# Halving the tile group of the load, layernorm and transpose pipeline, with the weight-split steps moved to match

A Trainium2 kernel in raw Bass, reviewed for correctness before it was run.

## The reference

~~~python
import numpy as np
import jax
import jax.numpy as jnp
def _softmax(x, axis=-1):
    return jax.nn.softmax(x, axis=axis)
def _gelu(x):
    return jax.nn.gelu(x, approximate=True)
def _silu(x):
    return jax.nn.silu(x)
def _sigmoid(x):
    return jax.nn.sigmoid(x)
def _layernorm(x, axis=-1, eps=1e-05):
    m = jnp.mean(x, axis=axis, keepdims=True)
    v = jnp.var(x, axis=axis, keepdims=True)
    return (x - m) / jnp.sqrt(v + eps)
def _scatter_add(tgt, idx, src, axis=0):
    return tgt.at[idx].add(src)
def _segment_sum(src, seg, n):
    return jax.ops.segment_sum(src, seg, n)
kernel_name = 'mk_prb_d1_jaxref_r8_73d949'
def setup_inputs(seed: int=0):
    np.random.seed(seed)
    _w = jnp.asarray
    def _L0_attn_setup():
        import jax, jax.numpy as jnp
        import numpy as np
        from math import sqrt
        ROPE_BASE = 6000.0
        def _rope_tables(seq_len, rope_dim, dtype):
            inv_freq = 1.0 / ROPE_BASE ** (jnp.arange(0, rope_dim, 2, dtype=jnp.float32) / rope_dim)
            t = jnp.arange(seq_len, dtype=jnp.float32)
            freqs = jnp.outer(t, inv_freq)
            emb = jnp.concatenate([freqs, freqs], axis=-1)
            return (jnp.cos(emb).astype(dtype), jnp.sin(emb).astype(dtype))
        def _rotate_half(x):
            x1, x2 = jnp.split(x, 2, axis=-1)
            return jnp.concatenate([-x2, x1], axis=-1)
        key = jax.random.key(seed)
        k1, k2, k3 = jax.random.split(key, 3)
        B, S, D = (2, 256, 128)
        H, DK = (16, 64)
        x = jax.random.normal(k1, (B, S, D), dtype=jnp.float32)
        W_qkv = jax.random.normal(k2, (3, H, DK, D), dtype=jnp.float32) * 0.02
        W_o = jax.random.normal(k3, (D, H * DK), dtype=jnp.float32) * 0.02
        return {'x': x, 'W_qkv': W_qkv, 'W_o': W_o}
    _L0_attn_in = _L0_attn_setup()
    def _L0_ffn_setup():
        import jax, jax.numpy as jnp
        import numpy as np
        TOP_K = 2
        key = jax.random.key(seed)
        ks = jax.random.split(key, 5)
        B, T, D, F, E = (2, 256, 128, 512, 8)
        x = jax.random.normal(ks[0], (B, T, D), dtype=jnp.float32)
        router_w = jax.random.normal(ks[1], (D, E + 1), dtype=jnp.float32) * 0.02
        router_b = jax.random.normal(ks[2], (E + 1,), dtype=jnp.float32) * 0.02
        w1 = jax.random.normal(ks[3], (E, D, F), dtype=jnp.float32) * 0.02
        w2 = jax.random.normal(ks[4], (E, F, D), dtype=jnp.float32) * 0.02
        return {'x': x, 'router_w': router_w, 'router_b': router_b, 'w1': w1, 'w2': w2}
    _L0_ffn_in = _L0_ffn_setup()
    _d = {'L0_attn_x': _L0_attn_in['x'], 'L0_attn_W_qkv': _L0_attn_in['W_qkv'], 'L0_attn_W_o': _L0_attn_in['W_o'], 'L0_ffn_router_w': _L0_ffn_in['router_w'], 'L0_ffn_router_b': _L0_ffn_in['router_b'], 'L0_ffn_w1': _L0_ffn_in['w1'], 'L0_ffn_w2': _L0_ffn_in['w2']}
    _x0 = _d['L0_attn_x']
    _d['L0_attn_x'] = jax.random.normal(jax.random.fold_in(jax.random.key(seed), 1), (32, 256, 128), dtype=_x0.dtype)
    del _x0
    return _d
def reference(L0_attn_x, L0_attn_W_qkv, L0_attn_W_o, L0_ffn_router_w, L0_ffn_router_b, L0_ffn_w1, L0_ffn_w2):
    def _L0_attn_ref(x, W_qkv, W_o):
        import jax, jax.numpy as jnp
        import numpy as np
        from math import sqrt
        ROPE_BASE = 6000.0
        def _rope_tables(seq_len, rope_dim, dtype):
            inv_freq = 1.0 / ROPE_BASE ** (jnp.arange(0, rope_dim, 2, dtype=jnp.float32) / rope_dim)
            t = jnp.arange(seq_len, dtype=jnp.float32)
            freqs = jnp.outer(t, inv_freq)
            emb = jnp.concatenate([freqs, freqs], axis=-1)
            return (jnp.cos(emb).astype(dtype), jnp.sin(emb).astype(dtype))
        def _rotate_half(x):
            x1, x2 = jnp.split(x, 2, axis=-1)
            return jnp.concatenate([-x2, x1], axis=-1)
        B, S, D = x.shape
        _, H, DK, _ = W_qkv.shape
        rope_dim = DK // 2
        qkv = jnp.einsum('bsm,qhdm->bqhsd', x, W_qkv)
        cos, sin = _rope_tables(S, rope_dim, x.dtype)
        qk = qkv[:, :2, :, :, :rope_dim]
        qk_rot = qk * cos + _rotate_half(qk) * sin
        qkv = qkv.at[:, :2, :, :, :rope_dim].set(qk_rot)
        Q, K, V = (qkv[:, 0], qkv[:, 1], qkv[:, 2])
        scores = jnp.einsum('bhqd,bhkd->bhqk', Q, K)
        causal = jnp.triu(jnp.ones((S, S), dtype=bool), k=1)
        scores = jnp.where(causal, -jnp.inf, scores) / sqrt(DK)
        attn = jax.nn.softmax(scores, axis=-1)
        out = jnp.einsum('bhqk,bhkd->bhqd', attn, V)
        out = out.transpose(0, 2, 1, 3).reshape(B, S, H * DK)
        return jnp.einsum('bsh,dh->bsd', out, W_o)
    def _L0_ffn_ref(x, router_w, router_b, w1, w2):
        import jax, jax.numpy as jnp
        import numpy as np
        TOP_K = 2
        E = w1.shape[0]
        logits = x @ router_w + router_b
        probs = jax.nn.softmax(logits, axis=-1)
        top_v, top_i = jax.lax.top_k(probs, TOP_K)
        gates = jnp.sum(jax.nn.one_hot(top_i, E + 1, dtype=x.dtype) * top_v[..., None], axis=-2)
        h = jax.nn.gelu(jnp.einsum('btd,edf->ebtf', x, w1), approximate=False)
        y = jnp.einsum('ebtf,efd->ebtd', h, w2)
        out = jnp.einsum('bte,ebtd->btd', gates[..., :E], y) + gates[..., E:] * x
        return out
    x = L0_attn_x
    xn = _layernorm(x, axis=-1)
    x = x + _L0_attn_ref(xn, L0_attn_W_qkv, L0_attn_W_o) + _L0_ffn_ref(xn, L0_ffn_router_w, L0_ffn_router_b, L0_ffn_w1, L0_ffn_w2)
    return x
_drawn_inputs = setup_inputs
def setup_inputs(seed=0):
    import zlib
    import numpy as np
    out = dict(_drawn_inputs(seed))
    spreads = {}
    factors = {'L0_ffn_router_b': 4.64,
     'L0_ffn_w1': 5.693,
     'L0_ffn_w2': 5.602,
     'L0_attn_W_qkv': 2.808,
     'L0_attn_W_o': 2.831}
    for name, (base, spread) in spreads.items():
        noise = np.random.default_rng([zlib.crc32(name.encode()), seed]).standard_normal(out[name].shape)
        drawn = base * np.exp(spread * noise) if base else spread * noise
        out[name] = jnp.asarray(drawn.astype(out[name].dtype))
    for name, factor in factors.items():
        out[name] = (out[name] * factor).astype(out[name].dtype)
    return out
~~~

## The kernel before

This version passed the check below.

Parts that the change does not touch are left out, as marked.

~~~python
from contextlib import ExitStack
import concourse.bass as bass
from concourse import mybir
F32 = mybir.dt.float32
F16 = mybir.dt.float16
I16 = mybir.dt.int16
I32 = mybir.dt.int32
ALU = mybir.AluOpType
ACT = mybir.ActivationFunctionType
AX = mybir.AxisListType
P = 128
B, SEQ, D = 32, 256, 128
H, DK = 16, 64
ROPE = DK // 2
E, F = 8, 512
NT = B * SEQ // P
TPS = SEQ // P
GRP = 4
NG = H // GRP
FB = F // P
TOP = 2
MID = B // 2
PER = NT // MID
EARLY = 4
ET = 2 * P
MAX_T = NT * P // ET
TILES = TOP * NT * P // ET + E
SPARE = P
ROWS = SPARE + TILES * ET
BODY = 4
BITS = E.bit_length() - 1
BACKS = 4
LC = 16
NL = NT // LC
LQ = LC // 4
W_SCALE = 64.0
UNSCALE = 1.0 / W_SCALE
EPS = 1e-5
MASKED = 3.0e38
PW = P + 2 * P
PROLOGUE = [("rest", 0), ("rest", 1), ("rope", 0), ("rope", 1), ("rest", 2), ("rest", 3), ("rope", 2), ("rope", 3),
            ("v_low", 0), ("v_low", 1)]
PAIRS = H // 2
OPENERS = ((0, "rope", 0), (0, "rest", 0), (1, "rope", 1), (1, "rest", 1), (2, "v_high", 0), (2, "rest", 2),
           (3, "rope", 2), (3, "v_high", 1), (4, "rope", 3), (4, "rest", 3))
USUAL = ((0, "rope", 1), (0, "rest", 2), (1, "rope", 2), (1, "rest", 3), (2, "rope", 3), (2, "v_high", 0),
         (4, "v_high", 1))
AHEAD = ((5, "rest", 0), (6, "rope", 0), (7, "rest", 1))
OUTPUT_OF = {0: (5, 1), 1: (3, 2)}
LAST_OUTPUT = 6
VALUES = ((6, "v_low", 0), (7, "v_low", 1))
PJ_BANKS = 2
ROPES = 4
STACKED = 16
LO_HI = ((1, 0), (0, 1), (0, 0))
MIX_AT = 3
EARLY_AT = ((), (0, 1), (2, 3), (), (), (), (), ())
T_LAG, PV_LAG, OUT_LAG, INV_LAG, SPLIT_LAG, BACK_LAG = 1, 2, 2, 3, 4, 2
DVE_TURNED = (2, 4, 6, 8)
QUAD = 4
OUTPUTS = 3
SUMS = 2 * QUAD
OPENING, FORMER, TURN, REOPEN, LATTER, FINAL = range(6)
FILLS = (OPENING, REOPEN)
def plan(b):
    nearer, further = b + 1 < B, b + 2 < B and b != MID - 1
    opening = b in (0, MID)
    steps = [(p, kind, j, b + 2) for p, kind, j in AHEAD if further]
    steps += [(p, kind, j, b if kind == "v_high" else b + 1)
              for p, kind, j in (OPENERS if opening else USUAL) if nearer or kind == "v_high"]
    for t, (p, back) in OUTPUT_OF.items():
        if b % MID >= back:
            steps.append((p, "y", t, b - back))
    if b in (MID - 1, B - 1):
        steps.append((LAST_OUTPUT, "y", 1, b - 1))
    steps += [(p, kind, j, b + 1) for p, kind, j in VALUES if nearer]
    return sorted(steps, key=lambda step: step[0])
UNITS = [(None, None, kind, j, 0) for kind, j in PROLOGUE]
for _b in range(B):
    UNITS += [(_b, s, kind, j, of) for s, kind, j, of in plan(_b)]
    if _b in (MID - 1, B - 1):
        UNITS += [(_b, PAIRS, "y", t, _b) for t in range(TPS)]
def sends_until(into, tile, n):
    return sum(1 for t in range(tile + 1) for k in range(TOP) if (t, k) < (tile, n) and sent_into(t, k) == into)
def sent_into(tile, n):
    return n if tile >= PER else 0
def attention_and_experts(nc, x, wqk, wvo, rw, rb, experts, tables, sorted_x, sorted_y, out):
    with ExitStack() as ctx:
        def sb(name, shape, dt):
            return ctx.enter_context(nc.sbuf_tensor(name, shape, dt))
        def sem(name):
            return ctx.enter_context(nc.semaphore(name))
        acc = sb("acc", [P, NT, D], F32)
        xnT_hi = sb("xnT_hi", [P, NT * P], F16)
        xnT_lo = sb("xnT_lo", [P, NT * P], F16)
        wqk_hi = sb("wqk_hi", [P, 16, P], F16)
        wqk_lo = sb("wqk_lo", [P, 16, P], F16)
        wvo_hi = sb("wvo_hi", [P, 2, H * DK], F16)
        wvo_lo = sb("wvo_lo", [P, 2, H * DK], F16)
        wv_hi, wv_lo = wvo_hi[:, 0, :], wvo_lo[:, 0, :]
        wo_hi, wo_lo = (w[:, 1, :].rearrange("p (j d) -> p j d", j=8) for w in (wvo_hi, wvo_lo))
        rw_f = sb("rw_f", [P, E + 1], F32)
        rw_hi = sb("rw_hi", [P, E + 1], F16)
        rw_lo = sb("rw_lo", [P, E + 1], F16)
        rb_all = sb("rb_all", [P, E + 1], F32)
        gates = sb("gates", [P, NT, TOP], F32)
        slots = sb("slots", [P, NT, TOP], I32)
# ... lines 108 to 176 left out
        bank = [ctx.enter_context(nc.psum_tensor(f"bank{i}", [P, 512], F32)) for i in range(8)]
        PJ, SC, TP = bank[0:2], bank[2:4], bank[4:6]
        PV = [b[:, 0:SEQ] for b in bank[6:8]]
        INV = [b[:, SEQ:2 * SEQ] for b in bank[6:8]]
        LG = bank[6:8]
        XB, HB, YB = bank[0:2], bank[2:6], bank[6:8]
# ... lines 183 to 188 left out
        mean_done, squared, var_done, rstd_done, xn_done = (sem(n) for n in ("mean_done", "squared", "var_done", "rstd_done", "xn_done"))
        xT_ready, xT_hi, xT_done, logits_ready, exp_logits = (sem(n) for n in ("xT_ready", "xT_hi", "xT_done", "logits_ready", "exp_logits"))
        logits_done, mixed = sem("logits_done"), sem("mixed")
        cleared, held_ready, behind_ready, routed, owned = (sem(n) for n in ("cleared", "held_ready", "behind_ready", "routed", "owned"))
        send_ready, cleared_second, rows_joined = sem("send_ready"), sem("cleared_second"), sem("rows_joined")
        sent = [sem("sent_first"), sem("sent_second")]
        pj_ready = sem("pj_ready")
        rest_hi, rest_lo = sem("rest_hi"), sem("rest_lo")
        turn_done, rope_sum, rope_hi = (sem(n) for n in ("turn_done", "rope_sum", "rope_hi"))
        q_rope_lo, k_rope_lo = sem("q_rope_lo"), sem("k_rope_lo")
        v_ready = sem("v_ready")
        q_stacked = [sem(f"q_stacked{r}") for r in range(GRP)]
        k_stacked = [sem(f"k_stacked{r}") for r in range(GRP)]
        s_ready, s_masked, exp_done, inv_done, t_ready, pv_done = (sem(n) for n in (
            "s_ready", "s_masked", "exp_done", "inv_done", "t_ready", "pv_done"))
        inv_hi, inv_ready, inv_turned = (sem(n) for n in ("inv_hi", "inv_ready", "inv_turned"))
        t_out = [sem("t_out_dve"), sem("t_out_act")]
        o_out, o_scaled, o_hi, o_done = sem("o_out"), sem("o_scaled"), sem("o_hi"), sem("o_done")
        y_done = sem("y_done")
        xs_in = [sem(f"xs_in{i}") for i in range(BODY)]
        xs_ready, xs_high, xs_done = (sem(n) for n in ("xs_ready", "xs_high", "xs_done"))
        h_ready, h_gelu, h_hi, h_hi_act, h_lo, y2_ready, y2_done = (sem(n) for n in (
            "h_ready", "h_gelu", "h_hi", "h_hi_act", "h_lo", "y2_ready", "y2_done"))
        ys_out = [sem(f"ys_out{i}") for i in range(2)]
        gathered = [sem(f"gathered{i}") for i in range(BACKS)]
        combined, stored = sem("combined"), sem("stored")
        block = ctx.enter_context(nc.Block())
        MADE = 6
        ZEROED = 3 + E + 1 + 3
        sorted_x2 = nc.dram_tensor("sorted_x2_dram", (ROWS, D), F32, kind="Internal").ap()
        x_tiles = x.rearrange("b (t p) d -> p (b t) d", p=P)
        out_tiles = out.rearrange("b (t p) d -> p (b t) d", p=P)
        def head_rows(unit, c):
            g = 8 * (unit // 2) + 4 * (c // 2) + 2 * (unit % 2)
            dims = slice(c % 2 * 16, c % 2 * 16 + 16)
            return raw_qk[:, g:g + 2, :].rearrange("p g (r n) -> p r g n", r=GRP)[:, :, :, dims]
        WQK = [(4 * unit + c, head_rows(unit, c)) for unit in range(4) for c in range(4)]
        def by_head(w):
            return w.rearrange("p (r g n) -> p r g n", r=GRP, g=2)
        def evicted(b, s):
            before = sum(1 for turned in DVE_TURNED if turned <= s)
            return (t_out[0], 4 * b + before) if s in DVE_TURNED else (t_out[1], 12 * b + s + 1 - before)
        def past(b, p, lag):
            return (b, p - lag) if p >= lag else None if b in (0, MID) else (b - 1, p - lag + PAIRS)
        def former_samples(body):
            body(0, 0, OPENING)
            for b in range(1, MID - 1):
                body(b, b % 2, FORMER)
            body(MID - 1, 1, TURN)
        def latter_samples(body):
            body(MID, 0, REOPEN)
            for b in range(MID + 1, B - 1):
                body(b, b % 2, LATTER)
            body(B - 1, 1, FINAL)
        def units_at(b, p):
            return [(kind, j, of, u, PJ[u % PJ_BANKS]) for u, (at, period, kind, j, of) in enumerate(UNITS) if (at, period) == (b, p)]
        def due(b, p, lag):
            then = past(b, p, lag)
            return units_at(*then) if then else []
        def parts(kind, j):
            of, first_c = q_part if j < 2 else k_part, 0 if kind == "rope" else 2
            return [of[:, first_c:first_c + 2, l, j % 2, :] for l in range(2)]
        def both(psum):
            return psum[:].rearrange("p (c t) -> p c t", c=2)
        def read_out(kind, j, of):
            return {"rest": (rest_lo, 4 * of + j + 1), "rope": (turn_done, ROPES * of + j + 1), "v_low": (v_ready, 4 * of + j + 1),
                    "v_high": (v_ready, 4 * of + j + 3), "y": (y_done, 2 * of + j + 1)}[kind]
        def bank_free(u):
            _, _, kind, j, of = UNITS[u - PJ_BANKS]
            return read_out(kind, j, of)
        @block.sync
        def _(sp):
            for i in range(NL):
                sp.dma_start(acc[:, i * LC:(i + 1) * LC, :], x_tiles[:, i * LC:(i + 1) * LC, :]).then_inc(x_in[i], 16)
                if i == 1:
                    sp.dma_start(raw_qk.rearrange("p g n -> p (g n)"), wqk[:, 0:16 * P]).then_inc(wqk_in, 16)
            sp.dma_start(raw_vo, wvo).then_inc(wvo_in, 16)
            def clear(rows, done):
                pair = rows.rearrange("(k p) d -> p k d", p=P)
                for i in range(4):
                    n = ROWS // P // 4
                    at, k = i * n, n if i < 3 else ROWS // P - 3 * n
                    sp.dma_start(pair[:, at:at + k, :], zero_rows.unsqueeze(1).broadcast_to([P, k, D])).then_inc(done, 16)
            sp.wait_ge(zeroed, ZEROED)
            clear(sorted_x, cleared)
            sp.dma_start(sorted_y[0:SPARE, :], zero_rows).then_inc(cleared, 16)
            clear(sorted_x2, cleared_second)
            def load_expert(e):
                sp.dma_start(raw_e[e], experts[:, e * 2 * F:(e + 1) * 2 * F]).then_inc(raw_in[e], 16)
            def stack(of, to, done, r):
                sp.dma_start(to[:, r, :, :, :].rearrange("p l u n -> p (l u n)"),
                             of[32 * r:32 * r + 32, :, :, :, :].rearrange("p c l u n -> p c (l u n)")).then_inc(done[r], 16)
            def stack_q(n, parity):
                sp.wait_ge(rest_lo, 4 * n + 2)
                sp.wait_ge(q_rope_lo, 2 * n + 2)
                for r in range(GRP):
                    stack(q_part, q_stack[parity], q_stacked, r)
            def stack_k(n, parity):
                sp.wait_ge(rest_lo, 4 * n + 4)
                sp.wait_ge(k_rope_lo, 2 * n + 2)
                for r in range(GRP):
                    stack(k_part, k_stack[parity], k_stacked, r)
            stack_q(0, 0)
            stack_k(0, 0)
            sp.wait_ge(split, 3)
            for e in range(EARLY):
                load_expert(e)
            def sample(b, parity, at):
                if at == OPENING:
                    sp.wait_ge(owned, 1)
                if at != FINAL:
                    stack_q(b + 1, 1 - parity)
                    stack_k(b + 1, 1 - parity)
                if at == TURN:
                    for r in range(GRP):
                        sp.wait_ge(q_stacked[r], STACKED * (b + 2))
                        sp.wait_ge(k_stacked[r], STACKED * (b + 2))
                    for e in range(EARLY, E):
                        load_expert(e)
                if at in (REOPEN, LATTER, FINAL):
                    store_former(b)
                if b >= MID + 2:
                    store_own(b - 2)
            def store_former(b):
                u = b - MID
                sp.wait_ge(combined, TOP * PER * u + TOP * TPS)
                tiles_at = slice(TPS * u, TPS * u + TPS) if isinstance(u, int) else bass.ds(TPS * u, TPS)
                sp.dma_start(out_tiles[:, tiles_at, :], acc[:, tiles_at, :]).then_inc(stored, 16)
            def store_own(b):
                sp.wait_ge(y_done, TPS * b + TPS)
                tiles_at = slice(TPS * b, TPS * b + TPS) if isinstance(b, int) else bass.ds(TPS * b, TPS)
                sp.dma_start(out_tiles[:, tiles_at, :], acc[:, tiles_at, :]).then_inc(stored, 16)
            former_samples(sample)
            def load(i, k):
                at = SPARE + i * ET
                for rows, to in ((sorted_x, xs), (sorted_x2, xs_second)):
                    tile = rows[at:at + ET, :] if isinstance(i, int) else rows[bass.ds(at, ET), :]
                    sp.dma_start(to[k], tile.rearrange("(k p) d -> p k d", p=P)).then_inc(xs_in[k], 16)
            for n in range(TOP):
                sp.wait_ge(sent[n], 16 * sends_until(n, NT, 0))
            sp.wait_ge(exp_done, H * MID)
            sp.wait_ge(y_done, TPS * (MID - 1))
            for i in range(BODY):
                load(i, i)
            def body(n, last):
                for k in range(BODY):
                    i = BODY * n + k
                    if not last:
                        sp.wait_ge(xs_ready, i + 1)
# ... lines 338 to 350 left out
        def _(pool):
# ... lines 352 to 377 left out
            for i in range(NL):
                ts = slice(i * LC, (i + 1) * LC)
                pool.wait_ge(var_done, i + 1)
                nc.gpsimd.tensor_tensor(rstd[:, ts], variance[:, ts], half[:, ts], ALU.pow).then_inc(rstd_done, 1)
# ... lines 382 to 434 left out
                    a, scale, add = acc[:, at, :], mix_scale[:, at:at + 1], mix_add[:, at:at + 1]
                    last = nc.gpsimd.tensor_scalar(a, a, scale, add, ALU.mult, ALU.add)
                last.then_inc(mixed, 1)
            def join_rows(i, k):
                pool.wait_ge(xs_in[k], 32 * (i // BODY) + 32)
                nc.gpsimd.tensor_tensor(xs[k], xs[k], xs_second[k], ALU.add).then_inc(rows_joined, 1)
            def gather(b, k):
                u = b - MID
                tile, n = (TPS * u if k < 4 else TPS * b) + k % 4 // TOP, k % TOP
                if not (u == 0 and k < BACKS):
                    pool.wait_ge(combined, TOP * PER * u + k - BACKS + 1)
                nc.gpsimd.indirect_dma_start(
                    out=stage[:, k % BACKS, :], out_offset=None, in_=sorted_y[0:ROWS, :],
                    in_offset=bass.IndirectOffsetOnAxis(ap=slots[:, tile, n:n + 1], axis=0)).then_inc(gathered[k % BACKS], 16)
            pool.wait_ge(routed, 1)
            pool.wait_ge(cleared, 16 * 5)
            def sample(b, parity, at):
                for p in range(PAIRS):
                    then = past(b, p, SPLIT_LAG)
                    if then:
                        o_split(8 * then[0] + then[1], then[1], then[0] % 2)
                    for kind, j, of, u, psum in due(b, p, 2):
                        if kind == "rope" and j < 2:
                            q_rope_low(j, of)
                    if b < MID:
                        if p % TOP == 0:
                            normalise_row(b, p // TOP)
                        send(b, p)
                    else:
                        gather(b, p)
                    for kind, j, of, u, psum in units_at(b, p):
                        if kind == "rope":
                            rope_add(j, of)
                    if p == MIX_AT:
                        if b >= MID:
                            mix(b)
                        elif b > 0:
                            mix(b - 1)
            def rest_of(b):
                if b == MID - 1:
                    mix(b)
                for p in range(PAIRS - SPLIT_LAG, PAIRS):
                    o_split(8 * b + p, p, b % 2)
            former_samples(sample)
            rest_of(MID - 1)
            for i in range(TILES):
                join_rows(i, i % BODY)
            for done in ys_out:
                pool.wait_ge(done, 16 * TILES // 2)
            latter_samples(sample)
            rest_of(B - 1)
        @block.scalar
        def _(act):
            def raw(dst, src):
                nc.scalar.activation(dst, src, ACT.Copy, scale=W_SCALE).then_inc(raw_hi, 1)
            def square(i):
                act.wait_ge(mean_done, i + 1)
                for t in range(LC):
                    at = i * LC + t
                    last = nc.scalar.activation(xn[i % 2][:, t, :], acc[:, at, :], ACT.Square, bias=neg_mean[:, at:at + 1],
                                                accum_out=squares[:, at:at + 1])
                last.then_inc(squared, 1)
            def xT_high(i):
                for q in range(LQ):
                    n = i * LQ + q
                    act.wait_ge(xT_ready, n + 1)
                    nc.scalar.activation(xnT_hi[:, n * 512:(n + 1) * 512], bank[n % 4][:], ACT.Copy).then_inc(xT_hi, 1)
            for i in range(NL):
                square(i)
                if i >= 1:
                    xT_high(i - 1)
                if i == 1:
                    act.wait_ge(const_in, 96)
                    raw(rw_hi[:], rw_f[:])
                    act.wait_ge(wqk_in, 16)
                    for at, of in WQK:
                        last = nc.scalar.activation(by_head(wqk_hi[:, at, :]), of, ACT.Copy, scale=W_SCALE)
                    last.then_inc(raw_hi, 1)
                if i == 2:
                    act.wait_ge(wvo_in, 16)
                    raw(wvo_hi[:].rearrange("p k n -> p (k n)"), raw_vo)
            xT_high(NL - 1)
            def rest_high(j, u, psum, m, staged_before):
                if staged_before:
                    if j % 2 == 0:
                        for done in (q_stacked if j < 2 else k_stacked):
                            act.wait_ge(done, STACKED * m)
                act.wait_ge(pj_ready, u + 1)
                nc.scalar.activation(parts("rest", j)[0], both(psum), ACT.Copy,
                                     scale=-UNSCALE / 8 if j < 2 else UNSCALE).then_inc(rest_hi, 1)
            def rope_high(j, m):
                act.wait_ge(rope_sum, ROPES * m + j + 1)
                nc.scalar.activation(parts("rope", j)[0], roped[j % 2], ACT.Copy).then_inc(rope_hi, 1)
            def v_copy(kind, t, u, psum, done):
                if done is not None:
                    act.wait_ge(pv_done, done)
                act.wait_ge(pj_ready, u + 1)
                at = 0 if kind == "v_low" else 512
                nc.scalar.activation(v_sb[:, t, at:at + 512], psum[:], ACT.Copy, scale=UNSCALE).then_inc(v_ready, 1)
            for n, (kind, j) in enumerate(PROLOGUE):
                if kind == "rest":
                    rest_high(j, n, PJ[n % PJ_BANKS], 0, False)
                elif kind == "rope":
                    rope_high(j, 0)
                else:
                    v_copy(kind, j, n, PJ[n % PJ_BANKS], None)
                if n == 1:
                    act.wait_ge(logits_done, 1)
                    nc.scalar.activation(prob, logit, ACT.Exp).then_inc(exp_logits, 1)
            def split_high(e):
                act.wait_ge(raw_in[e], 16)
                nc.scalar.activation(w_hi[:, e, :, :], raw_e[e].rearrange("p (k f) -> p k f", k=2),
                                     ACT.Copy, scale=W_SCALE).then_inc(raw_hi, 1)
            for e in range(EARLY):
                split_high(e)
            def t_evict(G, s):
                act.wait_ge(t_ready, G + 1)
                if not (isinstance(G, int) and G < 4):
                    act.wait_ge(pv_done, G - 3)
                nc.scalar.activation(probsT[:, s % 4, :], TP[s % 2][:, 0:PW], ACT.Copy).then_inc(t_out[1], 1)
            def o_copy(J, j):
                act.wait_ge(inv_turned, J + 1)
                if J >= OUTPUTS:
                    act.wait_ge(o_done, J - OUTPUTS + 1)
                nc.scalar.activation(o_whole[:, J % OUTPUTS, :], PV[j % 2], ACT.Copy).then_inc(o_out, 1)
            def exps(b, s, at_first):
                G = 16 * b + s
                act.wait_ge(s_masked, G + 1)
                if not (at_first and s < 4):
                    act.wait_ge(t_ready, G - 3)
                if not (at_first and s < SUMS) and s % QUAD == 0:
                    act.wait_ge(inv_done, G // QUAD - 1)
                for t, (at, w) in enumerate(((0, P), (P, 2 * P))):
                    last = nc.scalar.activation(probs[:, s % 4, at:at + w], masked[:, s % 4, at:at + w], ACT.Exp,
                                                bias=neg_max[:, s % 4, t:t + 1], scale=-1.0,
                                                accum_out=total[:, s % SUMS, t:t + 1])
                last.then_inc(exp_done, 1)
            def sample(b, parity, at):
                for p in range(PAIRS):
                    turned(past(b, p, OUT_LAG))
                    then = past(b, p, INV_LAG)
                    if then:
                        o_copy(8 * then[0] + then[1], then[1])
                    for s in (2 * p, 2 * p + 1):
                        exps(b, s, at == OPENING)
                    for kind, j, of, u, psum in units_at(b, p):
                        if kind == "rest":
                            rest_high(j, u, psum, of, True)
                        elif kind in ("v_low", "v_high"):
                            v_copy(kind, j, u, psum, 16 * of - 8 if kind == "v_low" else None if at == OPENING else 16 * of)
                    for kind, j, of, u, psum in due(b, p, 1):
                        if kind == "rope":
                            rope_high(j, of)
# ... lines 588 to 608 left out
                if not (isinstance(i, int) and i < 2):
                    act.wait_ge(h_ready, 2 * i - 2)
                nc.scalar.activation(xs_hi[k % 2], XB[k % 2][:, 0:ET], ACT.Copy).then_inc(xs_high, 1)
            def output(i, k, first):
                act.wait_ge(y2_ready, i + 1)
                if not first:
                    act.wait_ge(ys_out[k % 2], 16 * (i // 2) if isinstance(i, int) else 8 * (i - k % 2))
                nc.scalar.activation(ys[k % 2].rearrange("p k d -> p (k d)"), YB[k % 2][:, 0:ET], ACT.Copy).then_inc(y2_done, 1)
            def body(n, first, last):
                for k in range(BODY):
                    i = BODY * n + k
                    if not (last and k == BODY - 1):
                        xs_part(i + 1, k + 1)
                    for j in range(2):
                        act.wait_ge(h_ready, 2 * i + j + 1)
                        if not (first and k < 2):
                            act.wait_ge(h_lo, 2 * i + j - 3)
                        nc.scalar.activation(hid[k % 2 * 2 + j], HB[k % 2 * 2 + j][:], ACT.Gelu, scale=UNSCALE).then_inc(h_gelu, 1)
                    act.wait_ge(h_gelu, 2 * i + 2)
                    if not (first and k < 2):
                        act.wait_ge(y2_ready, i - 1)
                    nc.scalar.activation(hid_hi[k % 2][:, 2:4, :].rearrange("p f t -> p (f t)"), hid[k % 2 * 2 + 1],
                                         ACT.Copy).then_inc(h_hi_act, 1)
                    if not (first and k == 0):
                        output(i - 1, (k - 1) % BODY, first and k <= 2)
            xs_part(0, 0)
            body(0, True, False)
            with act.Fori(1, TILES // BODY - 1) as n:
                body(n, False, False)
            body(TILES // BODY - 1, False, True)
            nc.scalar.activation(warm[:], rstd[:, 0:1], ACT.Exp, scale=0.0)
            output(TILES - 1, BODY - 1, False)
            latter_samples(sample)
            rest_of(B - 1, FINAL)
        @block.vector
        def _(dve):
            steps = [0]
            def step(ins):
                steps[0] += 1
                ins.then_inc(dv, 1)
                dve.wait_ge(dv, steps[0])
            def low(dst, src, hi, n):
                dve.wait_ge(raw_hi, n)
                return nc.vector.scalar_tensor_tensor(dst, src, W_SCALE, hi, ALU.mult, ALU.subtract)
            def xT_low(i):
                for q in range(LQ):
                    n = i * LQ + q
                    dve.wait_ge(xT_hi, n + 1)
                    nc.vector.tensor_tensor(xnT_lo[:, n * 512:(n + 1) * 512], bank[n % 4][:],
                                            xnT_hi[:, n * 512:(n + 1) * 512], ALU.subtract).then_inc(xT_done, 1)
            def means(i):
                ts = slice(i * LC, (i + 1) * LC)
                dve.wait_ge(x_in[i], 16)
                step(nc.vector.reduce_sum(mix_add[:, ts], acc[:, ts, :], axis=AX.X))
                nc.vector.tensor_scalar(neg_mean[:, ts], mix_add[:, ts], -1.0 / D, None, ALU.mult).then_inc(mean_done, 1)
            def normalise(i):
                ts = slice(i * LC, (i + 1) * LC)
                dve.wait_ge(squared, i + 1)
                nc.vector.tensor_scalar(variance[:, ts], squares[:, ts], 1.0 / D, EPS, ALU.mult, ALU.add).then_inc(var_done, 1)
                if i >= 1:
                    xT_low(i - 1)
                dve.wait_ge(rstd_done, i + 1)
                for t in range(LC):
                    at = i * LC + t
                    last = nc.vector.tensor_scalar(xn[i % 2][:, t, :], acc[:, at, :], neg_mean[:, at:at + 1], rstd[:, at:at + 1],
                                                   ALU.add, ALU.mult)
                last.then_inc(xn_done, 1)
            means(0)
            for i in range(NL):
                if i + 1 < NL:
                    means(i + 1)
                normalise(i)
                if i == 1:
                    low(rw_lo[:], rw_f[:], rw_hi[:], 1).then_inc(split, 1)
                    for at, of in WQK:
                        hi, lo = by_head(wqk_hi[:, at, :]), by_head(wqk_lo[:, at, :])
                        for h in range(2):
                            last = low(lo[:, :, h, :], of[:, :, h, :], hi[:, :, h, :], 2)
                    last.then_inc(split, 1)
            low(wvo_lo[:].rearrange("p k n -> p (k n)"), raw_vo, wvo_hi[:].rearrange("p k n -> p (k n)"), 3).then_inc(split, 1)
            xT_low(NL - 1)
            best, key = variance, mix_add[:]
            def per_expert(v):
                return v.unsqueeze(2).broadcast_to([P, NT, E + 1])
            def router_logits():
                dve.wait_ge(logits_ready, 1)
                bias = rb_all[:].unsqueeze(1).broadcast_to([P, NT // 2, E + 1])
                for i in range(2):
                    last = nc.vector.scalar_tensor_tensor(
                        logit[:, i * NT // 2:(i + 1) * NT // 2, :],
                        LG[i][:, 0:NT // 2 * (E + 1)].rearrange("p (t e) -> p t e", e=E + 1),
                        UNSCALE, bias, ALU.mult, ALU.add)
                step(last)
                step(nc.vector.reduce_max(best, logit, axis=AX.X))
                nc.vector.tensor_tensor(logit, logit, per_expert(best), ALU.subtract).then_inc(logits_done, 1)
            def router_shares():
                dve.wait_ge(exp_logits, 1)
                step(nc.vector.reduce_sum(best, prob, axis=AX.X))
                step(nc.vector.reciprocal(key, best))
                step(nc.vector.tensor_tensor(prob, prob, per_expert(key), ALU.mult))
            def router_best(n, pick):
                ranks = rank[:].unsqueeze(1).broadcast_to([P, NT, E + 1])
                step(nc.vector.reduce_max(best, prob, axis=AX.X))
                step(nc.vector.tensor_tensor(pick, prob, per_expert(best), ALU.is_ge))
                step(nc.vector.tensor_tensor(pick, pick, ranks, ALU.mult))
            def router_choice(n, pick):
                step(nc.vector.reduce_max(key, pick, axis=AX.X))
                step(nc.vector.tensor_tensor(pick, pick, per_expert(key), ALU.is_equal))
                passed = skip if n == 0 else key
                step(nc.vector.scalar_tensor_tensor(passed, pick[:, :, E], UNSCALE, best, ALU.mult, ALU.mult))
                nc.vector.scalar_tensor_tensor(gates[:, :, n], best, UNSCALE, passed, ALU.mult, ALU.subtract)
                if n == 0:
                    step(nc.vector.scalar_tensor_tensor(prob, pick, -4.0, prob, ALU.mult, ALU.add))
                else:
                    step(nc.vector.tensor_tensor(skip, skip, key, ALU.add))
            def router_slots():
                chosen = [pick[:, :, 0:E].rearrange("p t e -> p e t") for pick in (pick0, pick1)]
                step(nc.vector.tensor_tensor(running, chosen[0], chosen[1], ALU.add))
                flat = running.rearrange("p e t -> p (e t)")
                step(nc.vector.tensor_tensor_scan(reached, flat, flat, 0.0, ALU.add, ALU.max))
                nc.vector.memset(held[:, 0:1], 0.0)
                counted = reached.rearrange("p (e t) -> p e t", e=E)
                nc.vector.tensor_copy(held[:, 1:], counted[:, :, NT - 1]).then_inc(held_ready, 1)
                nc.vector.memset(summed[:, :, 0:1], 0.0)
                nc.vector.memset(first_tile[:, 0:1], 0.0)
                dve.wait_ge(made, MADE)
                nc.vector.tensor_copy(lane, lane_i[:])
                step(nc.vector.tensor_copy(grid, grid_i))
                step(nc.vector.tensor_scalar(bounds, grid[:, 0:MAX_T], float(ET), None, ALU.mult))
                dve.wait_ge(behind_ready, 1)
                step(nc.vector.tensor_copy(summed[:, :, 1:], bank[6][:, 0:2 * E].rearrange("p (k e) -> p k e", k=2)))
                step(nc.vector.tensor_tensor(apart, summed[:, :, 1:], summed[:, :, 0:E], ALU.subtract))
                behind, count = apart[:, 0, :], apart[:, 1, :]
                step(nc.vector.tensor_tensor(fills, count.unsqueeze(2).broadcast_to([P, E, MAX_T]),
                                             bounds.unsqueeze(1).broadcast_to([P, E, MAX_T]), ALU.is_gt))
                step(nc.vector.reduce_sum(tiles, fills, axis=AX.X))
                step(nc.vector.tensor_tensor(base, behind, held[:, 0:E], ALU.subtract))
                step(nc.vector.tensor_tensor_scan(first_tile[:, 1:], tiles, tiles, 0.0, ALU.add, ALU.max))
                step(nc.vector.scalar_tensor_tensor(base, first_tile[:, 0:E], float(ET), base, ALU.mult, ALU.add))
                step(nc.vector.scalar_tensor_tensor(counted, counted, float(SPARE - 1), base.unsqueeze(2).broadcast_to([P, E, NT]),
                                                    ALU.add, ALU.add))
                slot = counted.rearrange("p e t -> p t e")
                for n, pick in enumerate((pick0, pick1)):
                    step(nc.vector.tensor_tensor(by_slot, pick[:, :, 0:E], slot, ALU.mult))
                    step(nc.vector.reduce_sum(best, by_slot, axis=AX.X))
                    step(nc.vector.scalar_tensor_tensor(best, pick[:, :, E], lane, best, ALU.mult, ALU.add))
                    step(nc.vector.tensor_copy(slots[:, :, n], best))
            def tile_experts():
                least = reached[0:1, 0:TILES * (E - 1)].rearrange("p (n e) -> p n e", e=E - 1)
# ... lines 758 to 950 left out
        def _(pe):
# ... lines 952 to 957 left out
            def logits(i):
                pe.wait_ge(xT_done, (i + 1) * LQ)
                pe.wait_ge(split, 1)
                for t in range(i * LC, (i + 1) * LC):
                    at = t % (NT // 2) * (E + 1)
                    ts = slice(t * P, (t + 1) * P)
# ... lines 964 to 1129 left out
def rotation_tables(np):
# ... lines 1131 to 1135 left out
    one = np.tile(one, (GRP, 1))
    return np.stack([one * np.float32(-UNSCALE / 8), one * np.float32(UNSCALE)]).astype(np.float32)
def kernel(**inputs):
# ... lines 1139 to 1164 left out
    args = [nc.dram_tensor(f"{n}_dram", a.shape, F32, kind="ExternalInput").ap() for n, a in arrays.items()]
    out = nc.dram_tensor("out_dram", (B, SEQ, D), F32, kind="ExternalOutput").ap()
    sorted_x, sorted_y = (nc.dram_tensor(n, (ROWS, D), F32, kind="Internal").ap() for n in ("sorted_x_dram", "sorted_y_dram"))
# ... lines 1168 to 1171 left out
~~~

## The change

The opening phase loads x, normalises it and transposes it in groups of `LC` token tiles. Groups of 8 instead of 16 let the statistics, normalisation and transposes start after a smaller first load and overlap more finely. The q/k weight load and its high/low split move to group 3, and the v/o high part moves to group 5, so they sit at about the same point of the token stream as before. The small router split stays at group 1, so router logits can start early.

~~~diff
--- before.py
+++ after.py
@@ -29,9 +29,9 @@
 ROWS = SPARE + TILES * ET
 BODY = 4
 BITS = E.bit_length() - 1
 BACKS = 4
-LC = 16
+LC = 8
 NL = NT // LC
 LQ = LC // 4
 W_SCALE = 64.0
 UNSCALE = 1.0 / W_SCALE
@@ -259,9 +259,9 @@
         @block.sync
         def _(sp):
             for i in range(NL):
                 sp.dma_start(acc[:, i * LC:(i + 1) * LC, :], x_tiles[:, i * LC:(i + 1) * LC, :]).then_inc(x_in[i], 16)
-                if i == 1:
+                if i == 3:
                     sp.dma_start(raw_qk.rearrange("p g n -> p (g n)"), wqk[:, 0:16 * P]).then_inc(wqk_in, 16)
             sp.dma_start(raw_vo, wvo).then_inc(wvo_in, 16)
             def clear(rows, done):
                 pair = rows.rearrange("(k p) d -> p k d", p=P)
@@ -505,13 +505,14 @@
                     xT_high(i - 1)
                 if i == 1:
                     act.wait_ge(const_in, 96)
                     raw(rw_hi[:], rw_f[:])
+                if i == 3:
                     act.wait_ge(wqk_in, 16)
                     for at, of in WQK:
                         last = nc.scalar.activation(by_head(wqk_hi[:, at, :]), of, ACT.Copy, scale=W_SCALE)
                     last.then_inc(raw_hi, 1)
-                if i == 2:
+                if i == 5:
                     act.wait_ge(wvo_in, 16)
                     raw(wvo_hi[:].rearrange("p k n -> p (k n)"), raw_vo)
             xT_high(NL - 1)
             def rest_high(j, u, psum, m, staged_before):
@@ -679,8 +680,9 @@
                     means(i + 1)
                 normalise(i)
                 if i == 1:
                     low(rw_lo[:], rw_f[:], rw_hi[:], 1).then_inc(split, 1)
+                if i == 3:
                     for at, of in WQK:
                         hi, lo = by_head(wqk_hi[:, at, :]), by_head(wqk_lo[:, at, :])
                         for h in range(2):
                             last = low(lo[:, :, h, :], of[:, :, h, :], hi[:, :, h, :], 2)
~~~

## The check

The check is the build for the chip, then a run in the instruction-level simulator with its race detector on. The run must end, and the outputs must be finite and agree with the reference within bounds. The ways it can end:

A. it passes
B. a data race: two accesses to the same memory (SBUF, PSUM or DRAM) that nothing orders, a PSUM bank conflict among them
C. a semaphore race: a wait that different increments can meet, or an increment or clear that is not ordered with a wait and can change what the wait sees
D. deadlock or hang: instructions wait on each other for ever, whether the build finds the cycle, the simulator stops, or the run times out
E. NaN or inf turns up in an output or on the way
F. wrong values: finite, but they differ from the reference by more than the check allows
G. a read of memory that was never written or still holds another tile's data, or an access out of bounds
H. the build refuses the kernel: no space, an operand or instruction that the hardware rules do not allow, or a check of the builder such as low-precision accumulation
I. the chip stops the program with an error

## The review, before the run

The constants become `NL` = 8 and `LQ` = 2. `NL * LQ` is still 16, so the final counts of `xT_ready`, `xT_hi` and `xT_done` do not change.

**`xn[i % 2]` reuse.** ACT `square(i)` writes it as scratch, DVE `normalise(i)` overwrites it after `squared >= i + 1`, and PE transposes it. The next writer is `square(i + 2)`. ACT runs `xT_high(i)` in iteration i+1, before `square(i + 2)`, and that call waits `xT_ready` up to 2i+2. All PE reads of group i are therefore finished. Safe.

**PSUM banks 0 to 3.** `bank[n % 4]` now gives banks 0,1 to even groups and 2,3 to odd groups. The previous user of group i's banks is group i-2. DVE runs `xT_low(i - 1)` before the writes that raise `xn_done` to i+1, and group i-2 is one step older still. A PE gated on `xn_done` thus finds its banks drained, with more slack than before. ACT's read precedes DVE's through `xT_hi`. The last users of the `PJ` banks are still n = 12 and 13. Safe.

**`raw_hi` and `split` numbering.** ACT raises `raw_hi` to 1 (router, i=1), 2 (wqk, i=3) and 3 (wvo, i=5); the experts follow. DVE waits for 1 at i=1, 2 at i=3 and 3 after the loop. `split` rises in the same order: router, wqk, wvo. `pe.wait_ge(split, 1)` in `logits` and `sp.wait_ge(split, 3)` keep their meaning.

**Deadlock around the moved steps.**
- DVE at i=3 waits for `raw_hi >= 2`. ACT first needs `mean_done >= 4`, and `means(4)` has already run.
- ACT also needs `xT_high(2)`, which needs `xT_ready >= 6`. That follows from `xn_done >= 3`, given in `normalise(2)`.
- `wqk_in` comes from SP after load 3, with no wait in front of it.
- ACT at i=5 needs `wvo_in`, whose DMA follows all x loads and waits for nothing.
- `logits(0)` needs `xT_done >= 2` and `split >= 1`. DVE gives both during or just after `normalise(1)`, with no need of a later transpose. No cycle.

**Statistics chain.** `x_in[i]`, `mean_done`, `squared`, `var_done` and `rstd_done` each count one per group, and every visible loop runs over `NL`. Pool's `pow` loop does too. `neg_mean` is read again by DVE only after its wait on ACT's `squared`. `means(i + 1)` is guarded by `i + 1 < NL`.

**Weight inputs.** DVE reads `rw_f`, `raw_qk` and `raw_vo` only after `raw_hi`, which ACT raises after `const_in`, `wqk_in` and `wvo_in` respectively. The DMAs are transitively ordered.

**Logits.** Groups 0 to 3 fill `LG[0]` and groups 4 to 7 fill `LG[1]`. Column offsets use `t % (NT // 2)`, so no group straddles a bank, and the columns match the earlier version.

**Resources.** `x_in` presumably gains four semaphores if it is sized by `NL`. About 80 are declared in the visible code, below the 256 on the core that the Trainium skill's overview page lists, of which some are reserved. The used part of `xn` only shrinks.

**Numerics.** The same per-tile operations run on the same data, so results should be unchanged.

**Least trusted place.** The hidden carving of `xn`, `raw_qk`, `raw_vo` and the router scratch, and the hidden transpose body. A rearrange with `t=LC` over a fixed buffer, or an index that assumes four quads per group, would fail at the build or corrupt data. The visible code uses `i * LQ + q` and `bank[n % 4]` rather than a bare `q`, which suggests the hidden code is parameterised too. Later overlays such as `raw_e` are loaded only after `stack_q(0, 0)`, which waits on projections downstream of the transposes.

Chances: A 0.86, B 0.03, C 0.01, D 0.03, E 0.005, F 0.015, G 0.01, H 0.035, I 0.005.

Forecast: A

## The result

The version passed the check. It also gave the right result on a Trainium2 chip.

## An earlier try

An earlier version of this change deadlocked:

~~~text
DeadlockException: Deadlock detected!
simulate(): machine quiescent with 72 timeline(s) still parked — deadlock:
  core 0 I-15158: parked on DeviceAcquire { device: Engine { engine: PE, component: WAIT_STAGE }, role: OTHER, parts: DeviceParts { mask: 65535, mode: 0 } }
  core 0 I-15158: parked on SemWait { wait: SyncWait { sync_type: semaphore, id: 120, ant_name: Some("split"), wait_mode: sem_ge_imm, wait_value: Some(1), wait_reg: None }, receive_overhead_ns: 29 }
  core 0 I-15159: parked on DeviceAcquire { device: Engine { engine: PE, component: WAIT_STAGE }, role: OTHER, parts: DeviceParts { mask: 65535, mode: 0 } }
  core 0 I-15160: parked on DeviceAcquire { device: Engine { engine: PE, component: WAIT_STAGE }, role: OTHER, parts: DeviceParts { mask: 65535, mode: 0 } }
  core 0 I-15161: parked on DeviceAcquire { device: Engine { engine: PE, component: WAIT_STAGE }, role: OTHER, parts: DeviceParts { mask: 65535, mode: 0 } }
  core 0 I-15162: parked on DeviceAcquire { device: Engine { engine: PE, component: WAIT_STAGE }, role: OTHER, parts: DeviceParts { mask: 65535, mode: 0 } }
[cut]
~~~

From that version to this one:

~~~diff
--- before.py
+++ after.py
@@ -497,21 +497,22 @@
             def xT_high(i):
                 for q in range(LQ):
                     n = i * LQ + q
                     act.wait_ge(xT_ready, n + 1)
                     nc.scalar.activation(xnT_hi[:, n * 512:(n + 1) * 512], bank[n % 4][:], ACT.Copy).then_inc(xT_hi, 1)
             for i in range(NL):
                 square(i)
                 if i >= 1:
                     xT_high(i - 1)
-                if i == 3:
+                if i == 1:
                     act.wait_ge(const_in, 96)
                     raw(rw_hi[:], rw_f[:])
+                if i == 3:
                     act.wait_ge(wqk_in, 16)
                     for at, of in WQK:
                         last = nc.scalar.activation(by_head(wqk_hi[:, at, :]), of, ACT.Copy, scale=W_SCALE)
                     last.then_inc(raw_hi, 1)
                 if i == 5:
                     act.wait_ge(wvo_in, 16)
                     raw(wvo_hi[:].rearrange("p k n -> p (k n)"), raw_vo)
             xT_high(NL - 1)
             def rest_high(j, u, psum, m, staged_before):
@@ -672,20 +673,21 @@
                     at = i * LC + t
                     last = nc.vector.tensor_scalar(xn[i % 2][:, t, :], acc[:, at, :], neg_mean[:, at:at + 1], rstd[:, at:at + 1],
                                                    ALU.add, ALU.mult)
                 last.then_inc(xn_done, 1)
             means(0)
             for i in range(NL):
                 if i + 1 < NL:
                     means(i + 1)
                 normalise(i)
+                if i == 1:
+                    low(rw_lo[:], rw_f[:], rw_hi[:], 1).then_inc(split, 1)
                 if i == 3:
-                    low(rw_lo[:], rw_f[:], rw_hi[:], 1).then_inc(split, 1)
                     for at, of in WQK:
                         hi, lo = by_head(wqk_hi[:, at, :]), by_head(wqk_lo[:, at, :])
                         for h in range(2):
                             last = low(lo[:, :, h, :], of[:, :, h, :], hi[:, :, h, :], 2)
                     last.then_inc(split, 1)
             low(wvo_lo[:].rearrange("p k n -> p (k n)"), raw_vo, wvo_hi[:].rearrange("p k n -> p (k n)"), 3).then_inc(split, 1)
             xT_low(NL - 1)
             best, key = variance, mix_add[:]
             def per_expert(v):
~~~

## Which parts matter

Each of these was run through the same check:

- the change without its part at lines 33 to 33 (from `LC = 16`) of the kernel before: deadlocked ("DeadlockException: Deadlock detected! / simulate(): machine quiescent with 26 timeline(s) still parked — deadlock: /   core 0 I-15323: parked on SemWait { wait: SyncWait { sync_type: semaphore, id: 127, ant_name: Some("xT_done"), wait_mode: sem_ge_imm, wait_value: Some(16), wait_reg: None }, receive_overhead_ns: 12 }")
- the change without its part at lines 263 to 263 (from `if i == 1:`) of the kernel before: passed the check
- the change without its part at lines 509 to 509 (from `act.wait_ge(wqk_in, 16)`) of the kernel before: passed the check

## Why

The risky part of this change is the order in which the engines meet each other, since the arithmetic per tile is the same.

**Router split against logits.** `logits` starts with `pe.wait_ge(xT_done, (i + 1) * LQ)` and then `pe.wait_ge(split, 1)`. With `LQ` = 2, the first call needs `xT_done` at 2 and the first `split`.
- DVE trip 1 calls `normalise(1)`, whose `xT_low(0)` raises `xT_done` to 2. Then `if i == 1:` gives the first `split`.
- That needs `raw_hi` at 1, which ACT gives in its trip 1 after `square(1)` and `xT_high(0)`.
- Of PE's transposes, the visible code of this path needs those of group 0 and no later ones.

The earlier try shows how narrow this is. It had the router split at trip 3 on both ACT and DVE, and the tool shows PE parked on `split` at 1.
- In code order, ACT trip 3 runs `xT_high(2)` before `raw(rw_hi[:], rw_f[:])`. DVE trip 3 runs `xT_low(2)` inside `normalise(3)` before the `low` that raises `split`. Both need PE's transposes of group 2.
- The PE code is left out, but the stop fits only if the parked `logits` stands ahead of those transposes. So PE waits for `split`, while DVE, which raises it, and ACT, whose `raw_hi` DVE needs first, both wait for PE.

Moving the router steps back to trip 1 on both engines removed the stop.

**Trip numbers against `NL`.** With `LC = 16` kept and the other parts applied, `NL` is 4 and `if i == 5:` never runs. ACT then never makes `wvo_hi`. DVE reaches `low(wvo_lo[:]...` needing `raw_hi` at 3, and that line stands before `xT_low(NL - 1)`. The last group's `xT_done` is never raised. The reported wait value of 16 equals `(3 + 1) * LQ` with `LQ` = 4, which fits the last `logits`; the printed message does not name the engine. With `NL` = 8, trip 5 exists.

**Order on `raw_hi`.** The value 2 must mean wqk and 3 must mean wvo. ACT gives them at trips 3 and 5. Had wvo stayed at trip 2 with wqk at 3, the wvo increment would have met DVE's wait for 2, and DVE could have read `wqk_hi` early (not run).

**DVE's wqk step.** Left at trip 1, it would wait for `raw_hi` at 2. ACT gives that in trip 3, after `square(3)`, which needs `mean_done` at 4. DVE calls `means(3)` only in trip 2, so that slip would also deadlock (not run).

**Free placements.** With SP's wqk load back at `if i == 1:`, or ACT's wqk copies left in trip 1, the check still passed. SP waits for nothing between the x loads, and ACT waits on `wqk_in` wherever the copies stand. Neither move by itself is needed to pass the check; undoing both together was not run.

**Buffers.**
- `xn[i % 2]`: `square(i + 2)` follows `xT_high(i)` on ACT, which waits for the `xT_ready` count of group i.
- `bank[n % 4]`: `xT_low(i - 1)` runs before `xn_done` reaches i + 1, and group i now reuses the banks of group i - 2.

How PE gates its writes lies in lines left out. The race detector reported nothing there in the passing run.

The evidence does not settle whether the smaller groups are faster, nor the exact PE order.

## On a chip

The result states that this version also gave the right result on a Trainium2 chip, so correctness is not left to the simulator alone. Nothing shown measures time, so whether groups of 8 help remains open. The Trainium skill's page "PSUM — Partial Sum Buffer" says that two engines accessing one bank and quadrant at once raise an error, that colliding reads mostly get wrong data, and that near the edge of the overlap this can happen without the error; here the order between engines on `bank[n % 4]` rests on semaphores.

## The review in hindsight

The review was right, and the deciding step was its check that `logits(0)` gets both of its waits "during or just after `normalise(1)`, with no need of a later transpose". The earlier try failed at exactly that point.

One step was thinner than it looks. For ACT at trip 3 it says `xT_ready >= 6` "follows from `xn_done >= 3`, given in `normalise(2)`". That is not enough: PE must also have passed any `logits` standing in front of those transposes, so the first `split` belongs in the argument. The last bullet of that list closes the gap for `logits(0)`, but the link between the two is not drawn.

The review also did not say that the steps tied to fixed trips depend on `NL`. `if i == 5:` needs `NL` to be at least 6, and the run with `LC = 16` kept shows the cost.

## What to carry to other kernels

When a loop's group size changes and one-off steps are pinned to trip numbers, check that every pinned trip still exists, and that steps sharing one counting semaphore keep their order on every engine. For each moved step, find every waiter on its semaphore and list what the giver must finish earlier in its own program, following the waits of other engines as well. If that list includes later work of the waiting engine, the kernel deadlocks, as the earlier try did. Before moving a load that has no wait in front of it, check that its reader waits for the load's full semaphore count and that nothing else still uses the destination at the new place.
